# A change to a kernel

A Trainium2 kernel in raw Bass. Each change is traced through the code before it is run; then its result is given, and at the end why.

## The reference

~~~python
import numpy as np
import jax
import jax.numpy as jnp
def _softmax(x, axis=-1):
    return jax.nn.softmax(x, axis=axis)
def _gelu(x):
    return jax.nn.gelu(x, approximate=True)
def _silu(x):
    return jax.nn.silu(x)
def _sigmoid(x):
    return jax.nn.sigmoid(x)
def _layernorm(x, axis=-1, eps=1e-05):
    m = jnp.mean(x, axis=axis, keepdims=True)
    v = jnp.var(x, axis=axis, keepdims=True)
    return (x - m) / jnp.sqrt(v + eps)
def _scatter_add(tgt, idx, src, axis=0):
    return tgt.at[idx].add(src)
def _segment_sum(src, seg, n):
    return jax.ops.segment_sum(src, seg, n)
kernel_name = 'mk_adj_ffn_d1_adj_r2_10da6a'
def setup_inputs(seed: int=0):
    np.random.seed(seed)
    _w = jnp.asarray
    def _rec_inputs():
        import jax
        import jax.numpy as jnp
        _gk = jax.random.key(seed)
        x = -0.0002928 + 1 * jax.random.normal(jax.random.fold_in(_gk, 1), (128, 64, 128), jnp.float32)
        _a = jax.random.bernoulli(jax.random.fold_in(_gk, 2), 0.125, (64, 64))
        _a = jnp.logical_or(_a, jnp.swapaxes(_a, -1, -2))
        _a = jnp.logical_or(_a, jnp.eye(64, dtype=bool))
        adj = _a.astype(jnp.int32)
        return (x, adj)
    x, adj = _rec_inputs()
    def _L0_gnn_setup():
        import jax, jax.numpy as jnp
        import numpy as np
        ALPHA = 0.2
        key = jax.random.key(seed)
        k1, k2, k3, k4 = jax.random.split(key, 4)
        B, N, Din, Dout = (8, 1024, 128, 128)
        h = jax.random.normal(k1, (B, N, Din), dtype=jnp.float32)
        adj = jax.random.randint(k2, (N, N), 0, 2, dtype=jnp.int32)
        w_bound = float(np.sqrt(6.0 / (Din + Dout)))
        a_bound = float(np.sqrt(6.0 / (2 * Dout + 1)))
        W = jax.random.uniform(k3, (Din, Dout), dtype=jnp.float32, minval=-w_bound, maxval=w_bound)
        a = jax.random.uniform(k4, (2 * Dout, 1), dtype=jnp.float32, minval=-a_bound, maxval=a_bound)
        return {'h': h, 'adj': adj, 'W': W, 'a': a}
    _L0_gnn_all = _L0_gnn_setup()
    _L0_gnn_in = {k: v for k, v in _L0_gnn_all.items() if k in ('W', 'a')}
    del _L0_gnn_all
    def _L0_ffn_setup():
        import jax, jax.numpy as jnp
        import numpy as np
        B, S, D, H, E, K = (8, 4096, 128, 512, 8, 2)
        key = jax.random.key(seed)
        ks = jax.random.split(key, 7)
        s_in = 1.0 / np.sqrt(D)
        s_hid = 1.0 / np.sqrt(H)
        return {'x': jax.random.normal(ks[0], (B, S, D), dtype=jnp.float32), 'Wg': jax.random.uniform(ks[1], (E, D), jnp.float32, -s_in, s_in), 'bg': jax.random.uniform(ks[2], (E,), jnp.float32, -s_in, s_in), 'W1': jax.random.uniform(ks[3], (E, H, D), jnp.float32, -s_in, s_in), 'b1': jax.random.uniform(ks[4], (E, H), jnp.float32, -s_in, s_in), 'W2': jax.random.uniform(ks[5], (E, D, H), jnp.float32, -s_hid, s_hid), 'b2': jax.random.uniform(ks[6], (E, D), jnp.float32, -s_hid, s_hid)}
    _L0_ffn_all = _L0_ffn_setup()
    _L0_ffn_in = {k: v for k, v in _L0_ffn_all.items() if k in ('Wg', 'bg', 'W1', 'b1', 'W2', 'b2')}
    del _L0_ffn_all
    return {'x': x, 'adj': adj, 'L0_gnn_W': _L0_gnn_in['W'], 'L0_gnn_a': _L0_gnn_in['a'], 'L0_ffn_Wg': _L0_ffn_in['Wg'], 'L0_ffn_bg': _L0_ffn_in['bg'], 'L0_ffn_W1': _L0_ffn_in['W1'], 'L0_ffn_b1': _L0_ffn_in['b1'], 'L0_ffn_W2': _L0_ffn_in['W2'], 'L0_ffn_b2': _L0_ffn_in['b2']}
def reference(x, adj, L0_gnn_W, L0_gnn_a, L0_ffn_Wg, L0_ffn_bg, L0_ffn_W1, L0_ffn_b1, L0_ffn_W2, L0_ffn_b2):
    import jax
    import jax.numpy as jnp
    def _L0_gnn_ref(h, adj, W, a):
        import jax, jax.numpy as jnp
        import numpy as np
        ALPHA = 0.2
        Wh = jnp.matmul(h, W)
        D = W.shape[1]
        e_src = jnp.matmul(Wh, a[:D])
        e_dst = jnp.matmul(Wh, a[D:])
        e = e_src + jnp.swapaxes(e_dst, 1, 2)
        e = jnp.where(e > 0, e, ALPHA * e)
        mask = (adj > 0)[None, :, :]
        e = jnp.where(mask, e, -jnp.inf)
        alpha_w = jax.nn.softmax(e, axis=-1)
        h_prime = jnp.matmul(alpha_w, Wh)
        return jax.nn.elu(h_prime)
    def _L0_ffn_ref(x, Wg, bg, W1, b1, W2, b2):
        import jax, jax.numpy as jnp
        import numpy as np
        B, S, D, H, E, K = (8, 4096, 128, 512, 8, 2)
        gate_scores = jnp.einsum('bsd,ed->bse', x, Wg) + bg
        topk_scores, topk_idx = jax.lax.top_k(gate_scores, K)
        topk_probs = jax.nn.softmax(topk_scores, axis=-1)
        combine = jnp.sum(topk_probs[..., None] * jax.nn.one_hot(topk_idx, E, dtype=x.dtype), axis=-2)
        out = jnp.zeros_like(x)
        for e in range(E):
            h = jax.nn.relu(jnp.einsum('bsd,hd->bsh', x, W1[e]) + b1[e])
            y = jnp.einsum('bsh,dh->bsd', h, W2[e]) + b2[e]
            out = out + combine[..., e:e + 1] * y
        return out
    x = x + _L0_gnn_ref(_layernorm(x, axis=-1), adj, L0_gnn_W, L0_gnn_a)
    x = x + _L0_ffn_ref(_layernorm(x, axis=-1), L0_ffn_Wg, L0_ffn_bg, L0_ffn_W1, L0_ffn_b1, L0_ffn_W2, L0_ffn_b2)
    return x
_drawn_inputs = setup_inputs
def setup_inputs(seed=0):
    import zlib
    import numpy as np
    out = dict(_drawn_inputs(seed))
    spreads = {}
    factors = {'L0_ffn_b1': 4.006, 'L0_ffn_b2': 3.186}
    for name, (base, spread) in spreads.items():
        noise = np.random.default_rng([zlib.crc32(name.encode()), seed]).standard_normal(out[name].shape)
        drawn = base * np.exp(spread * noise) if base else spread * noise
        out[name] = jnp.asarray(drawn.astype(out[name].dtype))
    for name, factor in factors.items():
        out[name] = (out[name] * factor).astype(out[name].dtype)
    return out
~~~

## The kernel

This version passes the check below. Parts that the changes do not touch are left out, as marked.

~~~python
import concourse.bass as bass
from concourse import mybir
from contextlib import ExitStack
F32 = mybir.dt.float32
F32R = mybir.dt.float32r
BF16 = mybir.dt.bfloat16
I32 = mybir.dt.int32
U32 = mybir.dt.uint32
ALU = mybir.AluOpType
ACT = mybir.ActivationFunctionType
AX = mybir.AxisListType.X
P = 128
NODES = 64
TOKENS = 128 * NODES
D = 128
H = 512
E = 8
SUB = 4
GROUP = SUB * P
GROUPS = TOKENS // GROUP
HC = H // P
WEIGHT, ID = D, D + 1
ROW = D + 2
CAP = TOKENS + GROUP
EPS = 1e-5
SLOPE = 0.2
AHEAD = 4
BATCHES = [slice(0, 1), slice(1, AHEAD)]
BATCH = AHEAD - 1
FULL = TOKENS // GROUP
BUFS = 4
QUADS = 7
POOL_SUMS = 4
FILL_STEP, FILL_NORM, FILL_TABLE = 3, 8, 45
EARLY_SUMS = 6
STAGES = 5
MASKED = -1e30
META = 4
FIRST = 1
HIGH, LOW = 9, 10
C_IDENT = 0
C_BEFORE = C_IDENT + P
C_EXPERT = C_BEFORE + P
C_BASE = C_EXPERT + 2 * SUB * E
C_TOKEN = C_BASE + SUB * E
C_PAD = C_TOKEN + 2 * SUB
C_FULL = C_PAD + SUB
C_END = C_FULL + FULL
def shape_constants(np):
    c = np.zeros((P, C_END), np.float32)
    c[:, C_IDENT:C_IDENT + P] = np.eye(P)
    c[:, C_BEFORE:C_BEFORE + P] = np.triu(np.ones((P, P)), 1)
    c[:, C_EXPERT:C_BASE] = np.tile(np.arange(E), 2 * SUB)
    c[:, C_BASE:C_TOKEN] = np.tile(np.arange(E) * CAP, SUB)
    for k in range(2):
        c[:, C_TOKEN + k * SUB:C_TOKEN + (k + 1) * SUB] = (np.arange(P)[:, None] * SUB + np.arange(SUB)[None, :]
                                                           + k * TOKENS - GROUP)
    c[:, C_PAD:C_FULL] = 2 * TOKENS + np.arange(P)[:, None] * SUB + np.arange(SUB)[None, :]
    c[:, C_FULL:C_END] = GROUP * (np.arange(FULL) + 1)
    return c
def gnn_moe_kernel(nc, x, adj, w, wt, a, wg_t, bg, w1_t, b1_t, w2_t, b2_t, consts, out):
    ctx = ExitStack()
    with ctx:
        def sb(name, shape, dt=F32):
            return ctx.enter_context(nc.sbuf_tensor(name, shape, dt))
        def sem(name):
            return ctx.enter_context(nc.semaphore(name))
        slots = nc.dram_tensor("expert_slots", [E * CAP, ROW], F32, kind="Internal").ap()
        moe_rows = nc.dram_tensor("moe_rows", [2 * TOKENS + GROUP, D], F32, kind="Internal").ap()
        moe_groups = moe_rows[0:2 * TOKENS, :].rearrange("(k g p s) d -> k g p (s d)", k=2, s=SUB, p=P)
        x_groups = x.rearrange("(g s p) d -> g p s d", s=SUB, p=P)
        out_groups = out.rearrange("(g s p) d -> g p s d", s=SUB, p=P)
        cst = sb("cst", [P, C_END])
        ident = cst[:, C_IDENT:C_IDENT + P]
        expert_no = cst[:, C_EXPERT:C_BASE].rearrange("p (k s e) -> p k s e", k=2, s=SUB)
        ident_b = sb("ident_b", [P, P], BF16)
        before_b = sb("before_b", [P, P], BF16)
        ones_b = sb("ones_b", [P, P], BF16)
        log_v = sb("log_v", [P, BATCH, SUB])
        root = sb("root", [P, BATCH, SUB])
# ... lines 81 to 100 left out
        pad_rows = sb("pad_rows", [P, SUB, ROW])
# ... lines 102 to 145 left out
        slot_p = sb("slot_p", [P, 2, SUB, E])
        slot_i = [sb(f"slot_i{q}", [P, 2 * SUB], I32) for q in range(2)]
        token_f = sb("token_f", [P, 2, SUB])
        count_f = sb("count_f", [P, GROUPS + 1, E])
        count_i = sb("count_i", [P, E], I32)
        blocks_f = sb("blocks_f", [P, E])
        blocks_i = sb("blocks_i", [P, E], I32)
        blocks_r = sb("blocks_r", [P, E])
        blocks_m = sb("blocks_m", [P, E])
        ones8 = sb("ones8", [P, E])
        until_f = sb("until_f", [P, E])
        until_i = sb("until_i", [P, E + 2], I32)
        late_f = sb("late_f", [P, GROUPS // 2 - 1])
        late_i = sb("late_i", [P, GROUPS // 2 - 1], I32)
        pairs_f = sb("pairs_f", [P, 1])
        short = sb("short", [P, FULL, 2, GROUPS // 2])
        due_f = sb("due_f", [P, FULL, 2])
        due_i = sb("due_i", [P, FULL, 2], I32)
        xs = sb("xs", [P, SUB, ROW])
        xh = sb("xh", [P, GROUP], F32R)
        xl = sb("xl", [P, GROUP], F32R)
        meta = sb("meta", [P, META, SUB, 2])
        hr = [v[:, :, :].rearrange("p s d -> p (s d)") for v in (z, score, prob, prob_t)]
        hh = sb("hh", [P, HC, GROUP], F32R)
        hl = sb("hl", [P, HC, GROUP], F32R)
        yb = sb("yb", [P, GROUP])
        ys = [hrelu, hexp, u, xn1]
        ysi = [sb(f"ysi{b}", [P, SUB], I32) for b in range(BUFS)]
        def moe_in(k, g):
            free = E if k == 0 else E - 1
            home = ((w1_raw, w2_raw), (w1_hi, w1_lo, w2_hi))[k][g // free][:, g % free]
            return home.bitcast(F32) if len(home.shape) == 2 else home.bitcast(F32).rearrange("p c d -> p (c d)")
        bank = [ctx.enter_context(nc.psum_tensor(f"bank{n}", [P, 512], F32)) for n in range(8)]
# ... lines 179 to 260 left out
        slotp_ok = sem("slotp_ok")
        token_ok = sem("token_ok")
        slot_ok = sem("slot_ok")
        base_ok = sem("base_ok")
        count_ok = sem("count_ok")
        blocks_ok = sem("blocks_ok")
        late_ok = sem("late_ok")
        landed = sem("landed")
        pool_sum_ok = sem("pool_sum_ok")
        table_ok = sem("table_ok")
        pads_out = sem("pads_out")
        pad0_out = sem("pad0_out")
        xs_in = sem("xs_in")
        xs_ps = sem("xs_ps")
        xh_ok = sem("xh_ok")
        xl_ok = sem("xl_ok")
        meta_ok = sem("meta_ok")
        h_ps = sem("h_ps")
        r_ok = sem("r_ok")
        hh_even_ok = sem("hh_even_ok")
        hh_odd_ok = sem("hh_odd_ok")
        hl_ok = sem("hl_ok")
        y_ps = sem("y_ps")
        yb_ok = sem("yb_ok")
        yt_ps = sem("yt_ps")
# ... lines 286 to 290 left out
        due_met = sem("due_met")
        moe_got, moe_got1 = ([sem(f"{n}{g}") for g in range(GROUPS)] for n in ("moe_got", "moe_got1_"))
        x_in, rows_out = ([sem(f"{n}{q}") for q in range(2)] for n in ("x_in", "rows_out"))
        scattered = [sem(f"scattered{b}") for b in range(BUFS)]
        def tiles(ap):
            return ap[:, :].rearrange("p (t j) -> p t j", t=SUB)
        def later(n):
            return not isinstance(n, int) or n > 0
        def norms(gx):
            return 2 if not isinstance(gx, int) or gx + AHEAD < GROUPS else 1
        def by_steps(eng, step):
            def at(t):
                step(t, [t - n if 0 <= t - n < GROUPS else None for n in range(STAGES)], t % 2, t // 2)
            for t in range(LOW):
                at(t)
            with eng.Fori(LOW // 2, GROUPS // 2 - 1) as m:
                for q in range(2):
                    step(2 * m + q, [2 * m + (q - n) for n in range(STAGES)], q, m)
            for t in range(GROUPS - 2, GROUPS + STAGES - 1):
                at(t)
        def block_bound(eng, e):
            return eng.value_load(until_i[0:1, e:e + 1], min_val=1, max_val=TOKENS * 2 // GROUP + E)
        def block_bounds(eng):
            eng.wait_ge(table_ok, 1)
            return [0] + [block_bound(eng, e) for e in range(E)]
        def pairs_and_rest(eng):
            eng.wait_ge(table_ok, 1)
            return [eng.value_load(until_i[0:1, E + n:E + n + 1], min_val=1, max_val=most) for n, most in ((0, E), (1, 2))]
        def all_sent(eng, pairs, rest):
            for b in range(2):
                eng.wait_ge(scattered[b], pairs * (16 * SUB) + 16 * SUB * QUADS)
            eng.wait_ge(scattered[2], rest * (16 * SUB) + 16 * SUB * QUADS)
            eng.wait_ge(scattered[3], 16 * SUB * (QUADS + 1))
        block = ctx.enter_context(nc.Block())
        @block.sync
        def _(sp):
            sp.dma_start(a_sb[:, :], a).then_inc(c_a, 16)
            sp.dma_start(cst[:, :], consts).then_inc(c_cst, 16)
            sp.dma_start(x_all[:, 0, :, :], x_groups[0]).then_inc(x_in[0], 16)
            sp.dma_start(wt_sb[:, :], wt).then_inc(c_wt, 16)
            sp.wait_ge(int_zeros, 1)
            sp.dma_start(adj_i[0:NODES, 0:NODES], adj).then_inc(c_adj0, 16)
            sp.dma_start(adj_i[NODES:P, NODES:P], adj).then_inc(c_adj1, 16)
            sp.dma_start(w_sb[:, :], w).then_inc(c_w, 16)
            sp.dma_start(x_all[:, 1, :, :], x_groups[1]).then_inc(x_in[1], 16)
            sp.dma_start(wg_sb[:, :], wg_t).then_inc(c_wg, 16)
            sp.dma_start(bg_sb[:, :], bg.partition_broadcast(P)).then_inc(c_bg, 16)
            with sp.Fori(1, GROUPS // 2) as m:
                for q in range(2):
                    sp.wait_ge(x_in[q], 16 * m)
                    sp.dma_start(x_all[:, bass.ds(2 * m + q, 1), :, :],
                                 x_groups[bass.ds(2 * m + q, 1)].rearrange("g p s d -> p g s d")).then_inc(x_in[q], 16)
            sp.dma_start(w1_raw[:, :, :], w1_t).then_inc(c_w1, 16)
            sp.dma_start(w2_raw[:, :, :, :], w2_t).then_inc(c_w2, 16)
            sp.dma_start(b1_sb[:, :, :], b1_t).then_inc(c_b1, 16)
            sp.dma_start(b2_sb[:, :], b2_t).then_inc(c_b2, 16)
            def pass_on(m, q):
                g = 2 * m + q
                xn2_due, sent, passed = [v if isinstance(v, int) else nc.snap(v) for v in
                                         (SUB * g + SUB, 16 * 2 * SUB * m, 32 * g)]
                sp.wait_ge(xn2_ok, xn2_due)
                if later(m):
                    sp.wait_ge(rows_out[q], sent)
                if later(g):
                    sp.wait_ge(rowx_ok, passed)
                for k in range(2):
                    sp.dma_start(rows[q][:, k, :, 0:D], xn2[q][:, :, :]).then_inc(rowx_ok, 16)
            for q in range(2):
                pass_on(0, q)
            with sp.Fori(1, GROUPS // 2) as m:
                for q in range(2):
                    pass_on(m, q)
            sp.wait_ge(pads_ok, 1)
            sp.wait_ge(table_ok, 1)
            n = sp.value_load(count_i[0:1, 0:1], min_val=0, max_val=TOKENS)
            sp.dma_start(slots[bass.ds(n, GROUP), :].rearrange("(p s) r -> p s r", s=SUB), pad_rows[:, :, :]).then_inc(pad0_out, 16)
            def load_block(first_row, i):
                sp.wait_ge(xs_ps, i + FIRST)
                sp.wait_ge(meta_ok, i + FIRST)
                sp.dma_start(xs[:, :, :], slots[bass.ds(first_row, GROUP), :].rearrange("(p s) r -> p s r", s=SUB)
                             ).then_inc(xs_in, 16)
            bounds = [0, block_bound(sp, 0)]
            with sp.Fori(0, bounds[1]) as i:
                own = nc.s_assert_within(i, 0, FULL - 1, skip_runtime_bounds_check_because="an expert has at most TOKENS tokens")
                for q in range(2):
                    due = sp.value_load(due_i[0:1, bass.ds(own, 1), q], min_val=16 * 2 * SUB, max_val=16 * 2 * SUB * (GROUPS // 2))
                    sp.wait_ge(rows_out[q], due)
                    sp.sem_inc(due_met, 1)
                sp.wait_ge(pad0_out, 16)
                load_block(own * GROUP, i)
            for q in range(2):
                sp.wait_ge(rows_out[q], 16 * 2 * SUB * (GROUPS // 2))
            for e in range(1, E):
                bounds.append(block_bound(sp, e))
                sp.wait_ge(pads_out, 16 * e)
                with sp.Fori(bounds[e], bounds[e + 1]) as i:
                    row = nc.s_assert_within((i - bounds[e]) * GROUP + e * CAP, e * CAP, (e + 1) * CAP - GROUP,
                                             skip_runtime_bounds_check_because="an expert has at most TOKENS tokens")
                    load_block(row, i)
            sp.wait_ge(xs_in, bounds[E] * 16)
            sp.sem_inc(xs_in, 16)
            def read_plane(k, g):
                sp.dma_start(moe_in(k, g), moe_groups[k, g]).then_inc((moe_got, moe_got1)[k][g], 16)
            sp.wait_ge(landed, bounds[E - 1])
            sp.sem_inc(due_met, 1)
            for g in range(GROUPS):
                read_plane(0, g)
            sp.wait_ge(late_ok, 4)
            for h in range(GROUPS // 2):
                due = bounds[E]
                if h < GROUPS // 2 - 1:
                    due = sp.value_load(late_i[0:1, h:h + 1], min_val=E - 1, max_val=TOKENS * 2 // GROUP + E)
                sp.wait_ge(landed, due)
                sp.sem_inc(due_met, 1)
                for g in (2 * h, 2 * h + 1):
                    read_plane(1, g)
        @block.gpsimd
        def _(pool):
            nc.gpsimd.memset(adj_i[:, :], 0).then_inc(int_zeros, 1)
            nc.gpsimd.memset(pad_rows[:, :, :], 0.0).then_inc(row_zeros, 1)
            pool.wait_ge(c_cst, 16)
            pool.wait_ge(row_zeros, 1)
            nc.gpsimd.tensor_copy(pad_rows[:, :, ID].bitcast(I32), cst[:, C_PAD:C_FULL]).then_inc(pads_ok, 1)
            def step(t, groups, q, m):
                gr = groups[4]
                if gr is not None:
                    pool.wait_ge(slot_ok, gr + 1)
                    pool.wait_ge(rowx_ok, 32 * (gr + 1))
                    pool.sem_inc(stood, 1)
                    for k in range(2):
                        for j in range(SUB):
                            nc.gpsimd.indirect_dma_start(
                                out=slots, out_offset=bass.IndirectOffsetOnAxis(
                                    ap=slot_i[q][:, k * SUB + j:k * SUB + j + 1], axis=0),
                                in_=rows[q][:, k, j, :], in_offset=None).then_inc(rows_out[q], 16)
            by_steps(pool, step)
            pairs, rest = pairs_and_rest(pool)
            def send_rows(i, b):
                pool.wait_ge(ys_ok, i + (FIRST + 2))
                pool.sem_inc(stood, 1)
                for t in range(SUB):
                    nc.gpsimd.indirect_dma_start(
                        out=moe_rows, out_offset=bass.IndirectOffsetOnAxis(ap=ysi[b][:, t:t + 1], axis=0),
                        in_=ys[b][:, t, :], in_offset=None).then_inc(scattered[b], 16)
            def land(b, sent):
                pool.wait_ge(scattered[b], sent * (16 * SUB))
                pool.sem_inc(landed, 1)
            def pool_sum(g):
                pool.wait_ge(moe_got[g], 16)
                x2 = x_all[:, g, :, :].rearrange("p s d -> p (s d)")
                nc.gpsimd.tensor_tensor(x2, x2, moe_in(0, g), ALU.add).then_inc(pool_sum_ok, 1)
            with pool.Fori(0, QUADS) as m:
                for b in range(BUFS):
                    send_rows(BUFS * m + b, b)
            for b in range(BUFS):
                pool.wait_ge(scattered[b], QUADS * (16 * SUB))
            pool.sem_inc(landed, BUFS * QUADS)
            with pool.Fori(0, pairs) as n:
                for b in range(2):
                    send_rows(2 * n + (BUFS * QUADS + b), b)
                for b in range(2):
                    land(b, n + (QUADS + 1))
            with pool.Fori(0, rest) as r:
                send_rows(2 * pairs + r + BUFS * QUADS, 2)
                land(2, r + (QUADS + 1))
            send_rows(2 * pairs + rest + BUFS * QUADS, 3)
            pool_sum(GROUPS - POOL_SUMS)
            land(3, QUADS + 1)
            for g in range(GROUPS - POOL_SUMS + 1, GROUPS):
                pool_sum(g)
        @block.scalar
        def _(act):
            nc.scalar.preload_act_table_set("natural_log_exp_and_others")
            act.wait_ge(c_cst, 16)
            nc.scalar.copy(act_scratch[:, :], cst[:, 0:1]).then_inc(yb_ok, FIRST)
            def high_halves(e):
                act.wait_ge(c_w1, 16)
                act.wait_ge(c_w2, 16)
                nc.scalar.copy(w1_hi[:, bass.ds(e, 1), :].rearrange("p e h -> p (e h)"),
                               w1_raw[:, bass.ds(e, 1), :].rearrange("p e h -> p (e h)"))
                nc.scalar.copy(w2_hi[:, bass.ds(e, 1), :, :].rearrange("p e c d -> p (e c d)"),
                               w2_raw[:, bass.ds(e, 1), :, :].rearrange("p e c d -> p (e c d)")).then_inc(hi_ok, 1)
            act.wait_ge(wa_ps, 1)
            nc.scalar.copy(w_a[:, :, :], ps_setup[:, 0:2 * P].rearrange("p (k j) -> p k j", k=2)).then_inc(wa_ok, 1)
            def first_root(b):
                n = BATCHES[b].stop - BATCHES[b].start
                act.wait_ge(var1_ok, b + 1)
                if b > 0:
                    act.wait_ge(rstd1_ok, b)
                nc.scalar.activation(log_v[:, 0:n, :], var1[:, BATCHES[b], :], ACT.Ln).then_inc(log1_ok, 1)
                act.wait_ge(log1_ok, b + 1)
                nc.scalar.activation(root[:, 0:n, :], log_v[:, 0:n, :], ACT.Exp, scale=-0.5).then_inc(root1_ok, 1)
            def step(t, groups, q, m):
# ... lines 484 to 532 left out
                if gx is not None:
# ... lines 534 to 536 left out
                    for j in range(SUB):
                        nc.scalar.activation(xn2[q][:, j, :], x_all[:, bass.ds(gx, 1), j, :].rearrange("p g d -> p (g d)"), ACT.Identity, bias=shift[:, j:j + 1],
                                             scale=rstds[:, bass.ds(gx, 1), 0, j]).then_inc(xn2_ok, 1)
                if g0 is not None:
                    act.wait_ge(wh_ps, g0 + 1)
# ... lines 542 to 554 left out
            def round_x(i):
                act.wait_ge(xs_ps, i + FIRST + 1)
                nc.scalar.copy(xh[:, :], ps_x[:, :]).then_inc(xh_ok, 1)
            round_x(0)
            bounds = [0]
            for e in range(E):
                bounds.append(block_bound(act, e))
                if e + 1 < E:
                    n = act.value_load(count_i[0:1, e + 1:e + 2], min_val=0, max_val=TOKENS)
                    act.dma_start(slots[bass.ds(n + (e + 1) * CAP, GROUP), :].rearrange("(p s) r -> p s r", s=SUB),
                                  pad_rows[:, :, :]).then_inc(pads_out, 16)
                with act.Fori(bounds[e], bounds[e + 1]) as i:
                    for c in range(HC):
                        act.wait_ge(h_ps, HC * i + (c + 1))
                        nc.scalar.activation(hr[c], ps_h[c][:, :], ACT.Relu, bias=b1_sb[:, e, c:c + 1]
                                             ).then_inc(r_ok, 1)
                        if c % 2:
                            nc.scalar.activation(hh[:, c, :], ps_h[c][:, :], ACT.Relu, bias=b1_sb[:, e, c:c + 1]
                                                 ).then_inc(hh_odd_ok, 1)
                    round_x(i + 1)
                    act.wait_ge(y_ps, i + 1)
                    nc.scalar.activation(yb[:, :], ps_y[:, :], ACT.Identity, bias=b2_sb[:, e:e + 1]
                                         ).then_inc(yb_ok, 1)
            for g in range(GROUPS):
                act.wait_ge(final_ok, g + 1)
                act.dma_start(out_groups[g], x_all[:, g, :, :]).then_inc(out_ok, 16)
            act.wait_ge(out_ok, 16 * GROUPS)
        @block.vector
        def _(dve):
            nc.vector.memset(ones_b[:, :], 1.0)
            nc.vector.memset(ones8[:, :], 1.0).then_inc(meta_ok, FIRST)
            nc.vector.memset(yb[:, :], 0.0).then_inc(ys_ok, FIRST + 1)
            nc.vector.memset(meta[:, :, :, :], 0.0)
            nc.vector.memset(count_f[:, 0, :], 0.0).then_inc(start_ok, 1)
            dve.wait_ge(c_cst, 16)
            nc.vector.tensor_copy(ident_b[:, :], ident)
# ... lines 591 to 604 left out
            def first_stats(b):
# ... lines 606 to 615 left out
                dve.wait_ge(aggr1_ok, b + 1)
                nc.vector.tensor_scalar(var1[:, BATCHES[b], :], mv1[:, BATCHES[b], :, 1], EPS, None, ALU.add).then_inc(var1_ok, 1)
            def first_rstd(b):
                n = BATCHES[b].stop - BATCHES[b].start
                dve.wait_ge(root1_ok, b + 1)
                nc.vector.tensor_tensor(square[:, 0:n, :], root[:, 0:n, :], root[:, 0:n, :], ALU.mult).then_inc(square1_ok, 1)
                dve.wait_ge(square1_ok, 2 * b + 1)
                nc.vector.scalar_tensor_tensor(square[:, 0:n, :], square[:, 0:n, :], -0.5, var1[:, BATCHES[b], :], ALU.mult, ALU.mult
                                               ).then_inc(square1_ok, 1)
                dve.wait_ge(square1_ok, 2 * b + 2)
                nc.vector.scalar_tensor_tensor(rstd1[:, BATCHES[b], :], square[:, 0:n, :], 1.5, root[:, 0:n, :], ALU.add, ALU.mult
                                               ).then_inc(rstd1_ok, 1)
            def step(t, groups, q, m):
# ... lines 629 to 631 left out
                if gr is not None:
                    dve.wait_ge(rank_ps, gr + 1)
                    dve.wait_ge(base_ok, gr + 1)
                    nc.vector.tensor_tensor(rank[:, :, :], ps_rank.rearrange("p (t e) -> p t e", t=SUB),
                                            base[:, :, :], ALU.add).then_inc(rank_ok, 1)
                    nc.vector.tensor_tensor(count_f[:, bass.ds(gr + 1, 1), :].rearrange("p g e -> p (g e)"), ps_count,
                                            count_f[:, bass.ds(gr, 1), :].rearrange("p g e -> p (g e)"), ALU.add
# ... lines 639 to 648 left out
                if gr is not None:
# ... lines 650 to 652 left out
                    with nc.allow_low_precision(reason="one term of a sum is a slot's number, the others are zero"):
                        nc.vector.tensor_reduce(slot_i[q][:, :], slot_p[:, :, :, :].rearrange("p k t e -> p (k t) e"),
                                                AX, ALU.add).then_inc(slot_ok, 1)
                if gx is not None and norms(gx) > 1:
                    dve.wait_ge(x_in[q], 16 * (m + 2))
# ... lines 658 to 671 left out
                if gx is not None:
                    dve.wait_ge(u_ok, gx + 1)
                    nc.vector.scalar_tensor_tensor(x_all[:, bass.ds(gx, 1), :, :].rearrange("p g s d -> p (g s) d"),
                                                   u[:, :, :], -1.0,
                                                   x_all[:, bass.ds(gx, 1), :, :].rearrange("p g s d -> p (g s) d"),
                                                   ALU.add, ALU.add).then_inc(x2_ok, 1)
                if gx is not None:
                    dve.wait_ge(x2_ok, gx + 1)
# ... lines 680 to 704 left out
                if gl is not None:
                    if later(gl):
                        dve.wait_ge(rowid_ok, gl)
                        dve.wait_ge(token_ok, gl)
                    nc.vector.tensor_scalar(token_f[:, :, :], token_f[:, :, :], float(GROUP), None, ALU.add).then_inc(token_ok, 1)
                if gx is not None:
                    for j in range(SUB):
# ... lines 712 to 761 left out
                if gx is not None:
                    dve.wait_ge(root2_ok, gx + 1)
                    n = norms(gx)
                    nc.vector.tensor_tensor(square2[:, 0:n, :], root2[:, 0:n, :], root2[:, 0:n, :], ALU.mult).then_inc(square2_ok, 1)
                if gl is not None:
                    dve.wait_ge(gape_ok, gl + 1)
                    nc.vector.tensor_scalar(gap_1[:, :], gap_e[:, :], 1.0, None, ALU.add).then_inc(gap1_ok, 1)
                if gx is not None:
                    dve.wait_ge(square2_ok, 2 * gx + 1)
# ... lines 771 to 777 left out
                if gx is not None:
# ... lines 779 to 781 left out
                    nc.vector.scalar_tensor_tensor(rstds[:, bass.ds(gx, 1), 0:n, :].rearrange("p g k s -> p (g k) s"), square2[:, 0:n, :],
                                                   1.5, root2[:, 0:n, :], ALU.add, ALU.mult).then_inc(rstd2_ok, 1)
                if gl is not None:
                    dve.wait_ge(p1_ok, gl + 1)
# ... lines 786 to 792 left out
                if gl is not None:
# ... lines 794 to 797 left out
                    nc.vector.scalar_tensor_tensor(rows[1 - q][:, 1, :, ID].bitcast(I32), above[:, :], -float(TOKENS), token_f[:, 1, :],
                                                   ALU.mult, ALU.add).then_inc(rowid_ok, 1)
                if isinstance(t, int) and t + 1 < len(BATCHES):
                    first_stats(t + 1)
# ... lines 802 to 805 left out
            def low_halves(e):
                dve.wait_ge(hi_ok, e + 1)
                for lo, raw, hi in ((w1_lo[:, bass.ds(e, 1), :], w1_raw[:, bass.ds(e, 1), :], w1_hi[:, bass.ds(e, 1), :]),
                                    (w2_lo[:, bass.ds(e, 1), :, :], w2_raw[:, bass.ds(e, 1), :, :],
                                     w2_hi[:, bass.ds(e, 1), :, :])):
                    flat = "p e h -> p (e h)" if raw is not None and len(raw.shape) == 3 else "p e c d -> p (e c d)"
                    last = nc.vector.tensor_tensor(lo.rearrange(flat), raw.rearrange(flat), hi.rearrange(flat).bitcast(F32),
                                                   ALU.subtract)
                last.then_inc(lo_ok, 1)
# ... lines 815 to 819 left out
            dve.wait_ge(blocks_ok, 1)
            nc.vector.tensor_scalar(blocks_i[:, :], blocks_f[:, :], 0.5 - 0.5 / GROUP, None, ALU.subtract).then_inc(blocks_ok, 1)
            dve.wait_ge(blocks_ok, 2)
            nc.vector.tensor_copy(blocks_r[:, :], blocks_i[:, :]).then_inc(blocks_ok, 1)
            dve.wait_ge(blocks_ok, 3)
            nc.vector.tensor_scalar(blocks_m[:, :], blocks_r[:, :], 1.0, None, ALU.max).then_inc(blocks_ok, 1)
            dve.wait_ge(blocks_ok, 4)
            nc.vector.tensor_tensor_scan(until_f[:, :], ones8[:, :], blocks_m[:, :], 0.0, ALU.mult, ALU.add).then_inc(blocks_ok, 1)
            dve.wait_ge(blocks_ok, 5)
            nc.vector.tensor_copy(until_i[:, 0:E], until_f[:, :])
# ... lines 830 to 833 left out
            nc.vector.tensor_tensor(short[:, :, :, :], cst[:, C_FULL:C_END][:, :, None, None].to_broadcast([P, FULL, 2, GROUPS // 2]),
                                    count_f[:, 0:GROUPS, 0].rearrange("p (m q) -> p q m", q=2)[:, None, :, :]
                                    .to_broadcast([P, FULL, 2, GROUPS // 2]), ALU.is_gt).then_inc(blocks_ok, 1)
            dve.wait_ge(blocks_ok, 7)
            nc.vector.scalar_tensor_tensor(blocks_f[:, 0:1], pairs_f[:, :], -2.0, until_f[:, E - 1:E], ALU.mult, ALU.add
                                           ).then_inc(blocks_ok, 1)
            dve.wait_ge(blocks_ok, 8)
            nc.vector.tensor_reduce(due_f[:, :, :], short[:, :, :, :], AX, ALU.add).then_inc(blocks_ok, 1)
            dve.wait_ge(blocks_ok, 9)
            nc.vector.tensor_scalar(until_i[:, E + 1:E + 2], blocks_f[:, 0:1], float(BUFS * QUADS + 1), None, ALU.subtract)
# ... lines 844 to 847 left out
            def low_x(i):
                dve.wait_ge(xh_ok, i + 1)
                nc.vector.tensor_tensor(xl[:, :], ps_x[:, :], xh[:, :].bitcast(F32), ALU.subtract).then_inc(xl_ok, 1)
            def keep_meta(i):
                dve.wait_ge(xs_in, 16 * (i + 1))
                nc.vector.tensor_copy(meta[:, bass.ds(i & (META - 1), 1), :, :].rearrange("p n t k -> p (n t) k"),
                                      xs[:, :, WEIGHT:ROW]).then_inc(meta_ok, 1)
            def weigh(i, b, sent):
                kept = (i + META) & (META - 1)
                dve.wait_ge(meta_ok, i + FIRST + 1)
                dve.wait_ge(yt_ps, i + 2)
                if later(sent):
                    dve.wait_ge(scattered[b], sent * (16 * SUB))
                nc.vector.tensor_tensor(ys[b][:, :, :], tiles(ps_yt), meta[:, bass.ds(kept, 1), :, 0].rearrange("p n t -> p (n t)")
                                        [:, :, None].to_broadcast([P, SUB, D]), ALU.mult)
                nc.vector.tensor_copy(ysi[b][:, :], meta[:, bass.ds(kept, 1), :, 1].rearrange("p n t -> p (n t)").bitcast(I32)
                                      ).then_inc(ys_ok, 1)
            def halve_hidden(i):
                dve.wait_ge(ys_ok, i + FIRST)
                for c in range(HC):
                    if c % 2 == 0:
                        dve.wait_ge(r_ok, HC * i + (c + 1))
                        nc.vector.tensor_copy(hh[:, c, :], hr[c]).then_inc(hh_even_ok, 1)
                    if c == 0:
                        keep_meta(i + 1)
                    if c % 2 == 0:
                        dve.wait_ge(hh_even_ok, HC // 2 * i + (c // 2 + 1))
                    else:
                        dve.wait_ge(hh_odd_ok, HC // 2 * i + (c // 2 + 1))
                    nc.vector.tensor_tensor(hl[:, c, :], hr[c], hh[:, c, :].bitcast(F32), ALU.subtract
                                            ).then_inc(hl_ok, 1)
                low_x(i + 1)
            def turn(i, b, sent):
                halve_hidden(i + 1)
                weigh(i, b, sent)
            nc.vector.tensor_scalar(late_f[:, :], count_f[:, 2:GROUPS:2, E - 1], float(GROUP - 1), 1.0 / GROUP, ALU.add, ALU.mult
                                    ).then_inc(late_ok, 1)
            dve.wait_ge(late_ok, 1)
            nc.vector.tensor_scalar(late_i[:, :], late_f[:, :], 0.5 - 0.5 / GROUP, None, ALU.subtract).then_inc(late_ok, 1)
            dve.wait_ge(late_ok, 2)
            nc.vector.tensor_copy(late_f[:, :], late_i[:, :]).then_inc(late_ok, 1)
            dve.wait_ge(late_ok, 3)
            nc.vector.tensor_tensor(late_i[:, :], late_f[:, :], until_f[:, E - 2:E - 1].to_broadcast([P, GROUPS // 2 - 1]), ALU.add
                                    ).then_inc(late_ok, 1)
            keep_meta(0)
            low_x(0)
            halve_hidden(0)
            for b in range(BUFS):
                turn(b, b, 0)
            with dve.Fori(1, QUADS) as m:
                for b in range(BUFS):
                    turn(BUFS * m + b, b, m)
            with dve.Fori(0, pairs) as n:
                for b in range(2):
                    turn(2 * n + (BUFS * QUADS + b), b, n + QUADS)
            with dve.Fori(0, rest) as r:
                turn(2 * pairs + r + BUFS * QUADS, 2, r + QUADS)
            def low_sum(g):
                dve.wait_ge(moe_got[g], 16)
                x2 = x_all[:, g, :, :].rearrange("p s d -> p (s d)")
                nc.vector.tensor_tensor(x2, x2, moe_in(0, g), ALU.add).then_inc(sum_ok, 1)
            for g in range(EARLY_SUMS):
                low_sum(g)
# ... lines 911 to 913 left out
            for g in range(GROUPS):
# ... lines 915 to 919 left out
                x2 = x_all[:, g, :, :].rearrange("p s d -> p (s d)")
                nc.vector.tensor_tensor(x2, x2, moe_in(1, g), ALU.add).then_inc(final_ok, 1)
        @block.tensor
        def _(pe):
            pe.wait_ge(c_cst, 16)
            pe.wait_ge(c_wt, 16)
            pe.wait_ge(a_rep_ok, 1)
            nc.tensor.matmul(ps_setup[:, 0:P], wt_sb[:, :], a_rep[:, 0, :], start=True, stop=True).then_inc(xs_ps, FIRST)
            nc.tensor.matmul(ps_setup[:, P:2 * P], wt_sb[:, :], a_rep[:, 1, :], start=True, stop=True).then_inc(wa_ps, 1)
            def fill(tile, n):
                for _ in range(n):
                    nc.tensor.matmul(tiles(tile), ident_b[:, :], mask_b[:, :, :], start=True, stop=True)
# ... lines 932 to 1012 left out
            def transpose_x(i):
                pe.wait_ge(xs_in, 16 * (i + 1))
                for t in range(SUB):
                    last = nc.tensor.transpose(ps_x[:, t * P:(t + 1) * P], xs[:, t, 0:D], ident)
                last.then_inc(xs_ps, 1)
            def transpose_y(i):
                pe.wait_ge(yb_ok, i + (FIRST + 1))
                pe.wait_ge(ys_ok, i + (1 + FIRST))
                for t in range(SUB):
                    last = nc.tensor.transpose(ps_yt[:, t * D:(t + 1) * D], yb[:, t * P:(t + 1) * P], ident)
                last.then_inc(yt_ps, 1)
# ... lines 1024 to 1049 left out
def kernel(x, adj, L0_gnn_W, L0_gnn_a, L0_ffn_Wg, L0_ffn_bg, L0_ffn_W1, L0_ffn_b1, L0_ffn_W2, L0_ffn_b2):
# ... lines 1051 to 1053 left out
    def laid(v):
        return np.ascontiguousarray(v)
# ... lines 1056 to 1071 left out
    aps = {n: nc.dram_tensor(n, v.shape, mybir.dt.from_np(v.dtype), kind="ExternalInput").ap() for n, v in arrays.items()}
    out = nc.dram_tensor("out", (TOKENS, D), F32, kind="ExternalOutput").ap()
# ... lines 1074 to 1077 left out
~~~

## The check

Each version is built for the chip and then run in the instruction-level simulator with its race detector on. The run must end, and the outputs must be finite and agree with the reference within bounds. A version can fail by a data race, a semaphore race, a deadlock, NaN or inf, wrong values, a read of memory that it has not written, or a refusal by the build. The simulator fills memory that was never written with NaN and refuses most reads of bytes that still belong to an earlier tile.

## Change 1, to the kernel above

~~~diff
--- before.py
+++ after.py
@@ -36,6 +36,7 @@
 STAGES = 5
 MASKED = -1e30
 META = 4
+LEAD = 2
 FIRST = 1
 HIGH, LOW = 9, 10
 C_IDENT = 0
@@ -65,7 +66,7 @@
             return ctx.enter_context(nc.sbuf_tensor(name, shape, dt))
         def sem(name):
             return ctx.enter_context(nc.semaphore(name))
-        slots = nc.dram_tensor("expert_slots", [E * CAP, ROW], F32, kind="Internal").ap()
+        slots = nc.dram_tensor("expert_slots", [E * CAP + LEAD * GROUP, ROW], F32, kind="Internal").ap()
         moe_rows = nc.dram_tensor("moe_rows", [2 * TOKENS + GROUP, D], F32, kind="Internal").ap()
         moe_groups = moe_rows[0:2 * TOKENS, :].rearrange("(k g p s) d -> k g p (s d)", k=2, s=SUB, p=P)
         x_groups = x.rearrange("(g s p) d -> g p s d", s=SUB, p=P)
@@ -155,8 +156,8 @@
         ones8 = sb("ones8", [P, E])
         until_f = sb("until_f", [P, E])
         until_i = sb("until_i", [P, E + 2], I32)
-        late_f = sb("late_f", [P, GROUPS // 2 - 1])
-        late_i = sb("late_i", [P, GROUPS // 2 - 1], I32)
+        late_f = sb("late_f", [P, GROUPS // 2 - 1, 2])
+        late_i = sb("late_i", [P, GROUPS // 2 - 1, 2], I32)
         pairs_f = sb("pairs_f", [P, 1])
         short = sb("short", [P, FULL, 2, GROUPS // 2])
         due_f = sb("due_f", [P, FULL, 2])
@@ -321,6 +322,11 @@
                 eng.wait_ge(scattered[b], pairs * (16 * SUB) + 16 * SUB * QUADS)
             eng.wait_ge(scattered[2], rest * (16 * SUB) + 16 * SUB * QUADS)
             eng.wait_ge(scattered[3], 16 * SUB * (QUADS + 1))
+        def load_block(eng, first_row, i):
+            eng.wait_ge(xs_ps, i + FIRST)
+            eng.wait_ge(meta_ok, i + FIRST)
+            eng.dma_start(xs[:, :, :], slots[bass.ds(first_row, GROUP), :].rearrange("(p s) r -> p s r", s=SUB)
+                          ).then_inc(xs_in, 16)
         block = ctx.enter_context(nc.Block())
         @block.sync
         def _(sp):
@@ -364,11 +370,6 @@
             sp.wait_ge(table_ok, 1)
             n = sp.value_load(count_i[0:1, 0:1], min_val=0, max_val=TOKENS)
             sp.dma_start(slots[bass.ds(n, GROUP), :].rearrange("(p s) r -> p s r", s=SUB), pad_rows[:, :, :]).then_inc(pad0_out, 16)
-            def load_block(first_row, i):
-                sp.wait_ge(xs_ps, i + FIRST)
-                sp.wait_ge(meta_ok, i + FIRST)
-                sp.dma_start(xs[:, :, :], slots[bass.ds(first_row, GROUP), :].rearrange("(p s) r -> p s r", s=SUB)
-                             ).then_inc(xs_in, 16)
             bounds = [0, block_bound(sp, 0)]
             with sp.Fori(0, bounds[1]) as i:
                 own = nc.s_assert_within(i, 0, FULL - 1, skip_runtime_bounds_check_because="an expert has at most TOKENS tokens")
@@ -377,33 +378,32 @@
                     sp.wait_ge(rows_out[q], due)
                     sp.sem_inc(due_met, 1)
                 sp.wait_ge(pad0_out, 16)
-                load_block(own * GROUP, i)
+                load_block(sp, own * GROUP, i)
             for q in range(2):
                 sp.wait_ge(rows_out[q], 16 * 2 * SUB * (GROUPS // 2))
-            for e in range(1, E):
+            for e in range(1, E - 1):
                 bounds.append(block_bound(sp, e))
                 sp.wait_ge(pads_out, 16 * e)
                 with sp.Fori(bounds[e], bounds[e + 1]) as i:
                     row = nc.s_assert_within((i - bounds[e]) * GROUP + e * CAP, e * CAP, (e + 1) * CAP - GROUP,
                                              skip_runtime_bounds_check_because="an expert has at most TOKENS tokens")
-                    load_block(row, i)
-            sp.wait_ge(xs_in, bounds[E] * 16)
-            sp.sem_inc(xs_in, 16)
+                    load_block(sp, row, i)
+            bounds.append(block_bound(sp, E - 1))
+            sp.wait_ge(pads_out, 16 * (E - 1))
+            for n in range(LEAD):
+                load_block(sp, (E - 1) * CAP + n * GROUP, bounds[E - 1] + n)
             def read_plane(k, g):
                 sp.dma_start(moe_in(k, g), moe_groups[k, g]).then_inc((moe_got, moe_got1)[k][g], 16)
-            sp.wait_ge(landed, bounds[E - 1])
-            sp.sem_inc(due_met, 1)
-            for g in range(GROUPS):
-                read_plane(0, g)
             sp.wait_ge(late_ok, 4)
-            for h in range(GROUPS // 2):
-                due = bounds[E]
-                if h < GROUPS // 2 - 1:
-                    due = sp.value_load(late_i[0:1, h:h + 1], min_val=E - 1, max_val=TOKENS * 2 // GROUP + E)
-                sp.wait_ge(landed, due)
-                sp.sem_inc(due_met, 1)
-                for g in (2 * h, 2 * h + 1):
-                    read_plane(1, g)
+            for k in range(2):
+                for h in range(GROUPS // 2):
+                    due = bounds[E - 1 + k]
+                    if h < GROUPS // 2 - 1:
+                        due = sp.value_load(late_i[0:1, h:h + 1, k], min_val=1, max_val=TOKENS * 2 // GROUP + E)
+                    sp.wait_ge(landed, due)
+                    sp.sem_inc(due_met, 1)
+                    for g in (2 * h, 2 * h + 1):
+                        read_plane(k, g)
         @block.gpsimd
         def _(pool):
             nc.gpsimd.memset(adj_i[:, :], 0).then_inc(int_zeros, 1)
@@ -425,16 +425,17 @@
                                 in_=rows[q][:, k, j, :], in_offset=None).then_inc(rows_out[q], 16)
             by_steps(pool, step)
             pairs, rest = pairs_and_rest(pool)
-            def send_rows(i, b):
+            def send_rows(i, b, landings=()):
                 pool.wait_ge(ys_ok, i + (FIRST + 2))
                 pool.sem_inc(stood, 1)
                 for t in range(SUB):
+                    if t == SUB // 2 and landings:
+                        for of, sent in landings:
+                            pool.wait_ge(scattered[of], sent * (16 * SUB))
+                        pool.sem_inc(landed, 1)
                     nc.gpsimd.indirect_dma_start(
                         out=moe_rows, out_offset=bass.IndirectOffsetOnAxis(ap=ysi[b][:, t:t + 1], axis=0),
                         in_=ys[b][:, t, :], in_offset=None).then_inc(scattered[b], 16)
-            def land(b, sent):
-                pool.wait_ge(scattered[b], sent * (16 * SUB))
-                pool.sem_inc(landed, 1)
             def pool_sum(g):
                 pool.wait_ge(moe_got[g], 16)
                 x2 = x_all[:, g, :, :].rearrange("p s d -> p (s d)")
@@ -442,20 +443,18 @@
             with pool.Fori(0, QUADS) as m:
                 for b in range(BUFS):
                     send_rows(BUFS * m + b, b)
-            for b in range(BUFS):
+            for b in range(BUFS - 1):
                 pool.wait_ge(scattered[b], QUADS * (16 * SUB))
-            pool.sem_inc(landed, BUFS * QUADS)
+            pool.sem_inc(landed, BUFS * QUADS - 1)
             with pool.Fori(0, pairs) as n:
-                for b in range(2):
-                    send_rows(2 * n + (BUFS * QUADS + b), b)
-                for b in range(2):
-                    land(b, n + (QUADS + 1))
+                send_rows(2 * n + BUFS * QUADS, 0, ((3, QUADS), (1, n + QUADS)))
+                send_rows(2 * n + (BUFS * QUADS + 1), 1, ((0, n + (QUADS + 1)),))
             with pool.Fori(0, rest) as r:
-                send_rows(2 * pairs + r + BUFS * QUADS, 2)
-                land(2, r + (QUADS + 1))
-            send_rows(2 * pairs + rest + BUFS * QUADS, 3)
+                send_rows(2 * pairs + r + BUFS * QUADS, 2, ((1, pairs + QUADS), (2, r + QUADS)))
+            send_rows(2 * pairs + rest + BUFS * QUADS, 3, ((2, rest + QUADS),))
             pool_sum(GROUPS - POOL_SUMS)
-            land(3, QUADS + 1)
+            pool.wait_ge(scattered[3], (QUADS + 1) * (16 * SUB))
+            pool.sem_inc(landed, 1)
             for g in range(GROUPS - POOL_SUMS + 1, GROUPS):
                 pool_sum(g)
         @block.scalar
@@ -572,6 +571,11 @@
                             nc.scalar.activation(hh[:, c, :], ps_h[c][:, :], ACT.Relu, bias=b1_sb[:, e, c:c + 1]
                                                  ).then_inc(hh_odd_ok, 1)
                     round_x(i + 1)
+                    if e == E - 1:
+                        row = nc.s_assert_within((i - bounds[e]) * GROUP + (e * CAP + LEAD * GROUP), e * CAP + LEAD * GROUP,
+                                                 (e + 1) * CAP + (LEAD - 1) * GROUP,
+                                                 skip_runtime_bounds_check_because="an expert has at most TOKENS tokens")
+                        load_block(act, row, i + LEAD)
                     act.wait_ge(y_ps, i + 1)
                     nc.scalar.activation(yb[:, :], ps_y[:, :], ACT.Identity, bias=b2_sb[:, e:e + 1]
                                          ).then_inc(yb_ok, 1)
@@ -880,14 +884,14 @@
             def turn(i, b, sent):
                 halve_hidden(i + 1)
                 weigh(i, b, sent)
-            nc.vector.tensor_scalar(late_f[:, :], count_f[:, 2:GROUPS:2, E - 1], float(GROUP - 1), 1.0 / GROUP, ALU.add, ALU.mult
+            nc.vector.tensor_scalar(late_f[:, :, :], count_f[:, 2:GROUPS:2, E - 2:E], float(GROUP - 1), 1.0 / GROUP, ALU.add, ALU.mult
                                     ).then_inc(late_ok, 1)
             dve.wait_ge(late_ok, 1)
-            nc.vector.tensor_scalar(late_i[:, :], late_f[:, :], 0.5 - 0.5 / GROUP, None, ALU.subtract).then_inc(late_ok, 1)
+            nc.vector.tensor_scalar(late_i[:, :, :], late_f[:, :, :], 0.5 - 0.5 / GROUP, None, ALU.subtract).then_inc(late_ok, 1)
             dve.wait_ge(late_ok, 2)
-            nc.vector.tensor_copy(late_f[:, :], late_i[:, :]).then_inc(late_ok, 1)
+            nc.vector.tensor_copy(late_f[:, :, :], late_i[:, :, :]).then_inc(late_ok, 1)
             dve.wait_ge(late_ok, 3)
-            nc.vector.tensor_tensor(late_i[:, :], late_f[:, :], until_f[:, E - 2:E - 1].to_broadcast([P, GROUPS // 2 - 1]), ALU.add
+            nc.vector.tensor_tensor(late_i[:, :, :], late_f[:, :, :], until_f[:, None, E - 3:E - 1].to_broadcast([P, GROUPS // 2 - 1, 2]), ALU.add
                                     ).then_inc(late_ok, 1)
             keep_meta(0)
             low_x(0)
~~~

### Trace

Step 1. The hunks in order.
- `LEAD = 2` is new, and `slots` grows by `LEAD * GROUP` = 1024 rows.
- `late_f` and `late_i` gain a last dim of 2.
- `load_block` moves out of the sync block and takes the engine.
- Sync: expert 7's loop becomes two loads. The wait and fake `sp.sem_inc(xs_in, 16)` after it go away. Plane 0 is read by pairs of groups, all but the last under `late_i[..., k]`.
- Pool: `land` goes. `send_rows` takes `landings` and does them after two of its four scatters. `landed` starts at 27 instead of 28.
- Scalar: in expert 7's loop each trip loads block `i + LEAD`.
- Vector: the `late` chain covers experts 6 and 7.

Step 2. Late arithmetic. `count_f[:, 2:GROUPS:2, E - 2:E]` has indices 2,4,...,14, so [P,7,2], equal to `late_f`. `until_f[:, None, E - 3:E - 1]` broadcasts until[5] and until[6], which are the starts of experts 6 and 7. For k=0, h=0 the due value is until[5] plus the blocks that hold expert 6's tokens of groups 0 and 1. A zero count gives 511/512 less 0.499, about 0.499, which rounds to 0. The plane homes in `moe_in` leave out expert 7 only for k=1, so plane 0's last possible expert is 6, and the due value covers it. `late_i[0:1, h:h + 1, k]` is one element, and `late_ok >= 4` comes before its first load. This closes.

Step 3. Does reading plane 0 earlier overwrite live weights? Its homes are `w1_raw` and `w2_raw`, for all eight experts. The version before already overwrote them after `landed >= bounds[E - 1]`, while expert 7 was still to come. Their printed readers are `high_halves` and `low_halves`. The call sites of `low_halves` and the hidden matmuls are left out, so nothing more is claimed. Plane 1's due value is at least until[6], so experts 0 to 6 are finished there.

Step 4. The `landed` count. Let N = bounds[E] = 29 + 2*pairs + rest. After the quads the pool waits for `scattered[0..2] >= 7*64` and adds 27, for blocks 0 to 26. Does block 23 (b=3) have an order? Block 27's `weigh` has `dve.wait_ge(scattered[b], sent * (16 * SUB))` with sent=6, and the pool waited for its `ys_ok`. So it does. Pair n=0: block 28 waits for `scattered[3]` 7, giving 28; block 29 waits for `scattered[0]` 8, giving 29. After the pairs the count is 27+2*pairs, after the rest N-2, in the last send N-1, and at the end N.

Step 5. Can a mid-send wait be met by other increments? The suspicious one is `(2, r + QUADS)` in a send that has itself issued two scatters on `scattered[2]`. With r=0 the value 448 was already waited for. With r=1 the value is 512, and 32 new increments could stand in for old ones. However, `turn(2 * pairs + r + BUFS * QUADS, 2, r + QUADS)` makes the vector engine wait for 512 before it raises the `ys_ok` that this send waits for. All 512 old increments are therefore in first. The other waits name buffers with no scatter of the current send. No semaphore race here.

Step 6. Does the later `landed` block the sums? `low_sum(0..5)` is placed before lines left out, perhaps with the last `weigh` after them; then `landed` can be only N-2 there. Those sums need h=0..2, whose due values are until[5] plus the blocks of expert 6's first six groups. Experts average about 2048 rows, four or five blocks, so N-2 is well above that. `pool_sum(12)` comes after `landed` = N-1, and every plane 0 due value is at most bounds[7], which is at most N-1. No cycle appears.

Step 7. The `xs` handoff between queues. The load of block i waits for `xs_ps >= i + FIRST` (transpose i-1) and `meta_ok >= i + FIRST` (keep_meta i-1). Both of those waited for `xs_in >= 16*i`. Only one load is in flight, even with two queues. On the first scalar trip i = bounds[7], the load of i+2 needs transpose i+1, which `round_x(i + 1)` already waited for, and keep_meta i+1, which `halve_hidden(i)` does after its c=0 `r_ok`, raised earlier in the same trip. There is no cycle. Expert 7's pad write is ordered by `sp.wait_ge(pads_out, 16 * (E - 1))` before the first two loads, and by their chain for the later ones.

Step 8. Which blocks does the scalar loop load? i runs from bounds[7] to N-1, so blocks bounds[7]+2 to N+1. Real blocks end at N-1. Blocks N and N+1 are surplus, and they replace the fake increment that let transpose N, keep_meta N and `round_x(N)` go on with old `xs` data.

Step 9. What is in the rows of those two loads? Let expert 7 have n rows and B = max(1, ceil(n/512)) blocks. Rows 7*CAP to 7*CAP+n-1 come from the scatters. The pad DMA writes exactly `bass.ds(n + (e + 1) * CAP, GROUP)`, rows n to n+511. Example n=2000: B=4, written rows 0 to 2511. Block N reads rows 2048 to 2559, so 2512 to 2559 were not written. Block N+1 reads 2560 to 3071, of which none was written. For every n, B*512 >= n, so block B+1 starts at or past n+512 and is wholly unwritten. Block B is wholly written only if n = B*512.

Step 10. Does anything else fill them? `slots` is `kind="Internal"`, and the printed writers are the two kinds of pad DMA and the indirect scatters. Other experts lie below 7*CAP. The extra 1024 rows in the declaration keep addresses in bounds and write nothing. Left-out lines could hold a fill, but none of the printed lines waits for one, and the one-GROUP pad per expert implies there is none.

Step 11. Consequence. The read of block N happens at the scalar trip i=N-2 (or, with one block in expert 7, by sync with n=1), before the end, on every schedule. The unwritten rows hold NaN; they enter `xs`, then `transpose_x(N)`, `ps_x`, `xh` and `keep_meta`. No later block is sent from them, so the output itself might stay finite. The reads still take never-written DRAM. The Trainium skill does not say what the chip leaves there; the check's own rule does.

Step 12. Weighing. Steps 2 to 7 close, apart from the unprinted matmul lines. The certain fault is the surplus load on the scalar queue of rows that neither scatter nor pad has written. It should be met first as a read of unwritten memory; NaN in `xs` or `ps_x` is the next symptom, if the DMA itself is let through. The forecast is a failure by an unwritten read.

Verdict before the run: it reads memory that it has not written, or goes out of bounds (chance of passing: 17 in 100).

### Result

The version produced NaN or inf.

~~~text
NonfiniteError: expert_slots has 37440 nan elements, 56.25%
~~~

## Trying a fix

Step 9 found this fault, and step 11 its NaN. In `expert_slots`, 37440 elements at `ROW` = 130 are 288 rows, 56.25% of 512: the unwritten part of block N when expert 7's count is 224 modulo 512. The repair must write `LEAD` further groups.

~~~diff
--- before.py
+++ after.py
@@ -390,5 +390,5 @@
                     load_block(sp, row, i)
             bounds.append(block_bound(sp, E - 1))
-            sp.wait_ge(pads_out, 16 * (E - 1))
+            sp.wait_ge(pads_out, 16 * (E - 1 + LEAD))
             for n in range(LEAD):
                 load_block(sp, (E - 1) * CAP + n * GROUP, bounds[E - 1] + n)
@@ -561,6 +561,7 @@
                 if e + 1 < E:
                     n = act.value_load(count_i[0:1, e + 1:e + 2], min_val=0, max_val=TOKENS)
-                    act.dma_start(slots[bass.ds(n + (e + 1) * CAP, GROUP), :].rearrange("(p s) r -> p s r", s=SUB),
-                                  pad_rows[:, :, :]).then_inc(pads_out, 16)
+                    for k in range(1 if e + 2 < E else 1 + LEAD):
+                        act.dma_start(slots[bass.ds(n + ((e + 1) * CAP + k * GROUP), GROUP), :].rearrange("(p s) r -> p s r", s=SUB),
+                                      pad_rows[:, :, :]).then_inc(pads_out, 16)
                 with act.Fori(bounds[e], bounds[e + 1]) as i:
                     for c in range(HC):
~~~

Expert 7's pads now cover rows n to n+1535, while block N+1 ends at or before row n+1534, or at row 1535 when n is 0. The largest address exactly meets the enlarged `slots`. Sync waits for all nine pads, and its first two loads order the scalar loads after them. The extra increments come after sync's wait for expert 6. The unwaited last load and the left-out lines remain the main risks. Chance of passing: 80 in 100.

The patched version passed the check.

The run confirms that the two further groups satisfy the check; the patched version was not run on a chip. For the check the patch cures the fault: every row that the surplus loads read is now written first. The lookahead stays; sync's first expert 7 loads now wait for both added pads. Loading real blocks alone and restoring `sp.sem_inc(xs_in, 16)` would be another place to mend, at the cost of reworking the last trips.

## Why change 1 failed

The rule is the check's: never-written memory is NaN, and enlarging `slots` only made addresses legal. Before the change the fake `sp.sem_inc(xs_in, 16)` stood in for a load past the last block, so old `xs` data was reread. A chip likely keeps its result: the printed Pool code sends blocks 0 to N-1 only, though some matmul lines are left out.

On a chip. Only the checker objects to this; by the code and the pages no harm to the result on a chip follows (not run).

The trace in hindsight. The forecast was right about the cause; steps 8 and 9 decided it, by finding the surplus blocks N and N+1 and the single pad of 512 rows. Step 12 is off on the form of the report: it expects a read of unwritten memory to be met first, and NaN only after that, in `xs` or `ps_x`. The message reports NaN in `expert_slots` itself, the DMA's source. Step 10's doubt about an unprinted fill is settled by the NaN count.

Step 4's count needs at least one pair, since only a pair's first send waits for `(3, QUADS)`; `min_val=1` only asserts it, but 16384 rows fill at least 32 blocks, so 2*pairs + rest is at least 3 and, if rest is at most 2 as its `max_val` asserts (the lines that compute both are left out in part), there is a pair.

Step 2's reason for plane 0 is wrong, though its conclusion stands: the homes in `moe_in` say which weights may be overwritten, not which experts a plane holds; the old wait for `landed` at `bounds[E - 1]` before plane 0 is what shows that expert 6 is its last.

Steps 3, 6 and 11 leaned on left-out matmul or sum lines; the patched version leaves the handoff through `xs_ps` and `meta_ok` and the `landed` code unchanged, and the check accepted it.

To carry over. When a prefetch runs past the last real block, list the surplus blocks that its last trips load and check that every row of them is written before the load, not only inside the enlarged tensor.
